# A change to a kernel

A Trainium2 kernel in raw Bass. Each change is traced through the code before it is run; then its result is given, and at the end why.

## The inputs

From the reference program:

~~~python
kernel_name = 'mk_xattn_ffn_d1_seqx_r4_1bff6b'
~~~

The reference program's inputs, by name, type and shape:

~~~text
x: float32 [4, 512, 512]
ctx_2048: float32 [4, 512, 512]
L0_xattn_Wq: float32 [512, 512]
L0_xattn_Wk: float32 [512, 512]
L0_xattn_Wv: float32 [512, 512]
L0_ffn_Wr: float32 [512, 7]
L0_ffn_br: float32 [7]
L0_ffn_gate_bias: float32 [7]
L0_ffn_Wup: float32 [7, 512, 512]
L0_ffn_bup: float32 [7, 512]
L0_ffn_Wgate: float32 [7, 512, 512]
L0_ffn_bgate: float32 [7, 512]
L0_ffn_Wdown: float32 [7, 512, 512]
L0_ffn_bdown: float32 [7, 512]
L0_ffn_Wsu: float32 [512, 512]
L0_ffn_bsu: float32 [512]
L0_ffn_Wsg: float32 [512, 512]
L0_ffn_bsg: float32 [512]
L0_ffn_Wsd: float32 [512, 512]
L0_ffn_bsd: float32 [512]
~~~

## The kernel

This version passes the check below. Parts that the changes do not touch are left out, as marked.

~~~python
from contextlib import ExitStack
import concourse.bass as bass
from concourse import mybir
FP32 = mybir.dt.float32
FP32R = mybir.dt.float32r
ALU = mybir.AluOpType
ACT = mybir.ActivationFunctionType
# ... lines 8 to 14 stand in the diff
    CTX = ctx_t.shape[3]
    DC = D // P
    HD = 16
    TILES = TOKENS // P
    BT = SEQ // P
    MT = CTX // P
    GROUPS = D // P
    HEADS = D // HD
    QUADS = 4
    UNITS = BATCH * GROUPS
    STEPS = 2 * MT
# ... lines 26 to 31 stand in the diff
            return ctx.enter_context(nc.semaphore(name))
        def sb(name, shape, dt=FP32):
            return ctx.enter_context(nc.sbuf_tensor(name, shape, dt))
        def asb(name, shape, dt=FP32):
# ... lines 36 to 41 left out
        w_raw = sb("w_raw", [P, 3, DC, D])
        x_sb = sb("x_sb", [P, TILES, D])
        ident = sb("ident", [P, P])
        raw_loaded = [sem(f"raw_loaded{m}") for m in range(3)]
# ... lines 46 to 71 left out
        xn = asb("xn", [P, 4, D])
# ... lines 73 to 90 left out
        ones_set, zeros_set, y_filled = sem("ones_set"), sem("zeros_set"), sem("y_filled")
# ... lines 92 to 104 left out
        passed = sem("passed")
# ... lines 106 to 112 left out
        def uses(bank):
            order = {"a": [("k", 0), ("k", 1)], "b": [("q", 0), ("q", 1), ("v", 0, 2)],
                     "tr": [("sum_k", 0), ("sum_q", 0), ("sum_q", 1)]}[bank]
            for u in range(UNITS):
                b, g, more, behind = batch_of(u)
                ahead = u + 2 < UNITS
# ... lines 119 to 138 left out
        def _(pool):
# ... lines 140 to 150 left out
            at = blocks[:].rearrange("p (a n) -> p a n", n=HD)
# ... lines 152 to 168 left out
        def _(sp):
# ... lines 170 to 172 left out
            for t in range(BT):
                sp.dma_start(x_sb[:, t, :], x_v[:, t, :]).then_inc(x_first[t], 16)
# ... lines 175 to 183 left out
            sp.dma_start(brt[:], bcast(b_router, ER)).then_inc(r_loaded, 16)
            sp.dma_start(gbt[:], bcast(gate_bias, ER)).then_inc(r_loaded, 16)
            sp.dma_start(x_sb[:, BT:, :], x_v[:, BT:, :]).then_inc(x_rest, 16)
# ... lines 187 to 195 stand in the diff
                    load_context(b + 1)
                else:
                    sp.dma_start(w_raw[:, 2], w_all[0, :, 2]).then_inc(raw_loaded[2], 16)
                    sp.wait_ge(b_ready, B_AT["q", UNITS - 1] + 1)
                    for m in range(2):
                        sp.dma_start(w_raw[:, m], w_all[0, :, m]).then_inc(raw_loaded[m], 16)
# ... lines 202 to 210 stand in the diff
        def _(pe):
            used = {"a": 0, "b": 0, "tr": 0}
            def begin(bank, at, use, free):
                assert at[use] == used[bank], (bank, use)
                used[bank] += 1
                if at[use]:
                    pe.wait_ge(free, at[use])
            def scored(u, s):
# ... lines 219 to 226 left out
                for part in (k_hi, k_lo):
                    for j in range(QUADS):
                        rows = slice(32 * j, 32 * j + 32)
# ... lines 230 to 233 left out
            def weighed(t):
# ... lines 235 to 242 left out
                for j in range(QUADS):
                    head = g * (P // HD) + 2 * j + ab
# ... lines 245 to 248 left out
            def three(at, stat, mov, first, last):
                for a, b in ((0, 0), (0, 1), (1, 0)):
                    ins = nc.tensor.matmul(at, stat[a], mov[b], start=(first and a + b == 0), stop=(last and a == 1),
# ... lines 252 to 302 left out
            def norm_transposes(b, i):
                if i:
                    begin("tr", TR_AT, ("t", b, i), tr_free)
                    at, ready = tr, tr_ready
                else:
                    begin("a", A_AT, ("t", b, i), a_free)
                    at, ready = bank_a, a_ready
# ... lines 310 to 546 left out
        def _(dve):
# ... lines 548 to 550 left out
            def done(ins):
                steps[0] += 1
                ins.then_inc(dve_step, 1)
                dve.wait_ge(dve_step, steps[0])
# ... lines 555 to 606 left out
            def norm_low(b, i):
                high = BT + 3 * (b - 1) + (1, 2, 0, 3)[i]
                if i:
                    take_tr(("t", b, i))
                    done(xt_low(tr[:], i, high))
                    dve.sem_inc(tr_free)
                else:
                    dve.wait_ge(a_ready, A_AT["t", b, i] + 1)
                    done(xt_low(bank_a[:], i, high))
                    dve.sem_inc(a_free)
                dve.sem_inc(xt_split)
            def norm_both(b, i):
# ... lines 619 to 622 left out
                dve.sem_inc(tr_free)
                dve.sem_inc(xt_split)
# ... lines 625 to 631 stand in the diff
                t = tile_of(b, i)
                nc.vector.tensor_tensor(gate[:, t:t + 2, :], tr[:, 0:2 * ER].rearrange("p (t e) -> p t e", e=ER),
                                        brt[:].unsqueeze(1).to_broadcast([P, 2, ER]), ALU.add).then_inc(tr_free, 1)
            def v_out(b, mt):
# ... lines 636 to 642 left out
                dve.sem_inc(free)
                dve.sem_inc(v_ready)
            def sums_q(u):
                take_tr(("sum_q", u))
                done(nc.vector.tensor_scalar(ssq[:], tr[:], HD * RMS_EPS, None, ALU.add))
                dve.sem_inc(tr_free)
                dve.sem_inc(ssq_ready)
# ... lines 650 to 690 left out
            def finalize(u, ab):
# ... lines 692 to 698 left out
                xs = x_sb[:, b * BT:(b + 1) * BT, g * P:(g + 1) * P]\
                    .rearrange("p t (j h d) -> p t j h d", h=2, d=HD)[:, :, :, ab, :]
                done(nc.vector.tensor_tensor(xs, xs, o_n[:], ALU.add))
            def step(u, s):
                b, g, more, behind = batch_of(u)
# ... lines 704 to 811 left out
            done(nc.vector.tensor_reduce(lower[:], blocks[:].rearrange("p (j n) -> p j n", n=32)[:, :, HD],
                                         axis=AX.X, op=ALU.add))
# ... lines 814 to 839 left out
                for s in range(STEPS):
                    step(u, s)
# ... lines 842 to 859 stand in the diff
        g_hi, g_lo = sb("g_hi", [P, DC, TS], FP32R), sb("g_lo", [P, DC, TS], FP32R)
        y_sb = sb("y_sb", [P, 2, D])
        whole = [P, TILES, ER]
        biased, key = sb("biased", whole), sb("key", whole)
        picked = sb("picked", [P, TILES + 1, ER])
        hot = sb("hot", [P, 2, TILES, ER])
        order, top = sb("order", [P, ER]), sb("top", [P, TILES])
        prob = sb("prob", [P, 2, TILES])
        before = sb("before", [P, P])
        ones = sb("ones", [P, P])
# ... lines 870 to 887 stand in the diff
        y_v = y_ps[:].rearrange("p j a n -> p j (a n)")
        b_loaded = [sem("b_loaded0"), sem("b_loaded1")]
        var_ready, rstd_ready, gates_read = sem("var_ready"), sem("rstd_ready"), sem("gates_read")
        t2_ready, t2_done, gate_part, sel_ready, exp_ready = (
            sem(n) for n in ("t2_ready", "t2_done", "gate_part", "sel_ready", "exp_ready"))
        iota_set, before_set, picked_ready, window_ready, window_read = (
            sem(n) for n in ("iota_set", "before_set", "picked_ready", "window_ready", "window_read"))
        start_ready, hots_ready, table_ready, index_ready = (
            sem(n) for n in ("start_ready", "hots_ready", "table_ready", "index_ready"))
        xg_first = sem("xg_first")
        xg_loaded, xt_ready, xh_done, xl_done = (sem(n) for n in ("xg_loaded", "xt_ready", "xh_done", "xl_done"))
        u_ready, uh_done, ul_done, z_ready, s_done = (
# ... lines 900 to 908 stand in the diff
            engine.wait_ge(start_ready, 1)
            def start_of(e):
                at = start_i[0:1, e:e + 1] if isinstance(e, int) else start_i[0:1, bass.ds(e, 1)]
                return engine.value_load(at, min_val=0, max_val=MOST)
            def expert(j, par, nth, first, end):
                head(j, par, nth, first + NA)
                if first_tile is not None:
# ... lines 916 to 922 stand in the diff
                expert(pair * 2 + 2, 0, pair + 1, s1, s2)
            s0, s1 = start_of(ER - 1), start_of(ER)
            expert(ER, 1, ER // 2, s0, s1)
            return s1
        @block2.sync
        def _(sp):
            def load_weights(j):
                for m in range(3):
                    sp.dma_start(w_raw[:, m], w_all[bass.ds(j, 1), :, m].rearrange("a p c n -> p (a c) n"))\
                      .then_inc(raw_loaded[m], 16)
            def load_biases(j, par):
                sp.dma_start(b_ug[:, par], b_up_gate[bass.ds(j, 1)].rearrange("a p m c -> p (a m) c"))\
# ... lines 935 to 978 stand in the diff
                    nc.gpsimd.indirect_dma_start(
# ... lines 980 to 989 stand in the diff
                                    pattern=[[1, P]], channel_multiplier=-1).then_inc(before_set, 1)
            for n in range(1, NA):
                rows(n)
# ... lines 993 to 1016 stand in the diff
                pe.wait_ge(n2_ready, TILES - BT + t + 1)
# ... lines 1018 to 1025 left out
            def gates(t):
                pe.wait_ge(t2_done, t + 1)
                place = (s_sb, g_sb)[t % 2]
                at = z_ps[:, 0].rearrange("p a n -> p (a n)")[:, t * ER:(t + 1) * ER]
# ... lines 1030 to 1032 left out
            def three(out_ps, stat, mov, first, last):
                for a, b in ((0, 0), (0, 1), (1, 0)):
                    ins = nc.tensor.matmul(out_ps, stat[a], mov[b], start=(first and a + b == 0),
                                           stop=(last and a == 1), skip_group_check=True)
                return ins
            def x_transposes(n):
                if isinstance(n, int) and n == 0:
                    pe.wait_ge(xg_first, 32)
                else:
                    pe.wait_ge(xg_loaded, n * 32)
                for b in range(2):
                    for a in range(2):
                        c = 2 * b + a
                        for h in range(2):
                            last = nc.tensor.transpose(xt_ps[:, b, a, h * P:(h + 1) * P],
                                                       xg[:, h, c * P:(c + 1) * P], ident[:])
                    last.then_inc(xt_ready, 1)
            def prefixes():
                pe.wait_ge(picked_ready, 1)
                pe.wait_ge(before_set, 2)
                at = xt_ps[:, 0].rearrange("p a n -> p (a n)")[:, 0:(TILES + 1) * ER]\
# ... lines 1054 to 1059 left out
                last.then_inc(window_ready, 1)
                pe.wait_ge(window_read, 1)
            def table_part(w):
                pe.wait_ge(hots_ready, w + 1)
                at = xt_ps[:, 0].rearrange("p a n -> p (a n)")[:, 0:COLS]
                for i in range(PART):
# ... lines 1066 to 1074 stand in the diff
                if ahead:
                    ahead()
                for b in range(2):
                    if not known or n:
                        pe.wait_ge(g_done, n * 4 + (2 * b - 2))
                    if known and n == 0 and b == 0:
                        pe.wait_ge(lo_done, 1)
                    for c in range(DC):
                        for a in range(2):
                            cols = slice((2 * b + a) * P, (2 * b + a + 1) * P)
                            last = three(u_ps[:, b, a, :], (w[:, 0, 0, c, cols], w[:, 1, 0, c, cols]),
                                         (x_hi[:, c, :], x_lo[:, c, :]), c == 0 and a == 0, c == DC - 1)
# ... lines 1087 to 1094 stand in the diff
                    if not known or n:
                        pe.wait_ge(s_done, n * 4 + (2 * b - 2))
                    else:
                        pe.wait_ge(gates_read, 1)
                    for c in range(DC):
                        if b == 0:
                            pe.wait_ge(ul_done, n * 4 + (c + 1))
                        for a in range(2):
                            cols = slice((2 * b + a) * P, (2 * b + a + 1) * P)
# ... lines 1104 to 1112 stand in the diff
                    pe.wait_ge(lo_done, 3)
                for c in range(DC):
                    pe.wait_ge(gl_done, n * 4 + (c + 1))
                    for h in range(2):
                        rows = slice(h * P, (h + 1) * P)
# ... lines 1118 to 1127 left out
            x_transposes(0)
            tile(0, 0, behind_up=last_gates)
# ... lines 1130 to 1143 stand in the diff
                act.wait_ge(raw_loaded[m], j * 16 + 16)
                nc.scalar.activation(w_sb[:, par, 0, m], w_raw[:, m], ACT.Copy).then_inc(hi_done, 1)
            def x_high(n):
# ... lines 1147 to 1153 stand in the diff
                        c = 2 * b + a
# ... lines 1155 to 1162 stand in the diff
                    act.wait_ge(z_ready, n * 2 + (b + 1))
                    if not isinstance(n, int) or n:
                        act.wait_ge(g_done, n * 4)
                    for a in range(2):
# ... lines 1167 to 1174 stand in the diff
                return lambda: [split(j, par, m) for m in ms]
            def choice_exp():
                act.wait_ge(sel_ready, 1)
                nc.scalar.activation(prob[:], prob[:], ACT.Exp).then_inc(exp_ready, 1)
            split(0, 0, 0)
            x_high(0)
            split(0, 0, 1)
            split(0, 0, 2)
            act.wait_ge(b_loaded[0], 32)
# ... lines 1184 to 1202 stand in the diff
            def done(ins):
                steps[0] += 1
                ins.then_inc(dve2, 1)
                dve.wait_ge(dve2, steps[0])
            def split(j, par, m):
                dve.wait_ge(hi_done, j * 3 + (m + 1))
                nc.vector.tensor_tensor(w_sb[:, par, 1, m], w_raw[:, m], w_sb[:, par, 0, m].bitcast(FP32),
                                        ALU.subtract).then_inc(lo_done, 1)
            def splits(j, par, ms):
                return lambda: [split(j, par, m) for m in ms]
            def x_low(n):
                for b in range(2):
                    dve.wait_ge(xh_done, n * 2 + (b + 1))
                    two = slice(2 * b, 2 * b + 2)
                    nc.vector.tensor_tensor(x_lo[:, two, :], xt_ps[:, b], x_hi[:, two, :].bitcast(FP32), ALU.subtract)\
                      .then_inc(xl_done, 1)
# ... lines 1219 to 1226 left out
            def norm(t):
                nc.vector.tensor_scalar(y_sb[:, t % 2, :], x_sb[:, last_batch + t, :], mv2[:, t, 0:1],
                                        rsqrt[:, 0, t:t + 1], ALU.subtract, ALU.mult).then_inc(n2_ready, 1)
# ... lines 1230 to 1232 left out
            def last_gates():
                for t in range(BT):
# ... lines 1235 to 1237 left out
                    place = (s_sb, g_sb)[t % 2]
                    nc.vector.tensor_copy(place[:, :, 0:P], xt_ps[:, t % 2].rearrange("p a (h n) -> p (a h) n", n=P))\
                      .then_inc(t2_done, 1)
                    if t + 2 < BT:
                        dve.wait_ge(n2_stored[t % 2], 16 * (TILES // 2 - 1))
                        norm(t + 2)
                dve.wait_ge(gate_part, BT)
                gates = z_ps[:, 0].rearrange("p a n -> p (a n)")[:, 0:BT * ER].rearrange("p (t e) -> p t e", e=ER)
                nc.vector.tensor_tensor(gate[:, last_batch:, :], gates, brt[:].unsqueeze(1)
                                        .to_broadcast([P, BT, ER]), ALU.add).then_inc(gates_read, 1)
# ... lines 1248 to 1257 stand in the diff
                done(nc.vector.tensor_reduce(top[:], biased[:], axis=AX.X, op=ALU.max))
                done(nc.vector.tensor_tensor(key[:], biased[:], top[:].unsqueeze(2).to_broadcast(whole), ALU.is_equal))
                done(nc.vector.tensor_tensor(key[:], key[:], order[:].unsqueeze(1).to_broadcast(whole), ALU.mult))
                done(nc.vector.tensor_reduce(top[:], key[:], axis=AX.X, op=ALU.max))
# ... lines 1262 to 1267 left out
            def chosen():
                nc.vector.tensor_tensor(picked[:, 0:TILES, :], hot[:, 0], hot[:, 1], ALU.add).then_inc(picked_ready, 1)
                done(nc.vector.tensor_tensor(top[:], prob[:, 0, :], prob[:, 1, :], ALU.max))
                nc.vector.tensor_tensor(prob[:], prob[:], top[:].unsqueeze(1).to_broadcast(both), ALU.subtract)\
                  .then_inc(sel_ready, 1)
            def probabilities():
                dve.wait_ge(exp_ready, 1)
# ... lines 1275 to 1280 stand in the diff
                                      .rearrange("p (t e) -> p t e", e=ER)).then_inc(window_read, 1)
            def starts():
                dve.wait_ge(window_read, 1)
                done(nc.vector.tensor_scalar(tiles_i[:], prefix[:, TILES, :], float(TS - 1), None, ALU.add))
# ... lines 1285 to 1291 left out
            def positions():
                slots = prefix[:, 0:TILES, :]
                done(nc.vector.scalar_tensor_tensor(slots, start_f[:, 0:ER].unsqueeze(1).to_broadcast(whole),
                                                    float(TS), slots, ALU.mult, ALU.add))
# ... lines 1296 to 1340 stand in the diff
                    for a in range(2):
                        c = 2 * b + a
                        nc.vector.scalar_tensor_tensor(u_lo[:, c, :], u_ps[:, b, a, :], bias[:, c:c + 1],
                                                       u_hi[:, c, :].bitcast(FP32), ALU.add, ALU.subtract)\
# ... lines 1345 to 1352 stand in the diff
                    b, a = divmod(c, 2)
                    dve.wait_ge(s_done, n * 4 + (c + 1))
                    nc.vector.scalar_tensor_tensor(g_sb[:, c, :], u_ps[:, b, a, :], bias[:, c:c + 1],
                                                   s_sb[:, c, :], ALU.add, ALU.mult).then_inc(g_done, 1)
                    dve.wait_ge(g_done, n * 4 + (c + 1))
                    nc.vector.tensor_copy(g_hi[:, c, :], g_sb[:, c, :]).then_inc(gh_done, 1)
# ... lines 1359 to 1379 stand in the diff
            def stored():
                for par in range(2):
                    dve.wait_ge(n2_stored[par], 16 * TILES // 2)
            tile(0, 0, x_tile=0, before_x=last_gates, during_z=steps_of(lambda: split(0, 0, 2), begin_choice),
# ... lines 1384 to 1416 stand in the diff
    from concourse.bass_utils import run_bass_kernel_spmd
    nc = bacc.Bacc("TRN2", target_bir_lowering=False, num_devices=1, dynamic_dma_scratch_size=8192)
# ... lines 1419 to 1428 left out
    b = np.stack([np.concatenate([f[s][None], f[r], f[s][None]]) for r, s in (("bup", "bsu"), ("bgate", "bsg"))],
                 axis=1)
    arrays = {
# ... lines 1432 to 1442 left out
    }
    arrays = {k: np.ascontiguousarray(v) for k, v in arrays.items()}
# ... lines 1445 to 1453 stand in the diff
~~~

## The check

Each version is built for the chip and then run in the instruction-level simulator with its race detector on. The run must end, and the outputs must be finite and agree with the reference within bounds. A version can fail by a data race, a semaphore race, a deadlock, NaN or inf, wrong values, a read of memory that it has not written, or a refusal by the build. The simulator fills memory that was never written with NaN and refuses most reads of bytes that still belong to an earlier tile. The race detector takes semaphore waits and drains, with what follows from them, as order. Queue order serves between TensorE's matmuls and transposes, except in the row-tile case below; on another engine it does not order a compute instruction's write after an earlier compute instruction's read, whatever the distance. It also counts as data races, when nothing orders them, two engines on one PSUM bank and 32-partition quadrant, reads included; two matmuls from different row tiles of one tiling mode into one bank and quadrant; and two Pool instructions in which different Q7 cores both read or both write the same 16 partitions, the cores being counted from each operand's start partition. A wait on an engine's compute instruction covers its earlier compute instructions. Most reads of SBUF or PSUM bytes last written under another tensor's name are refused, padding included.

## Change 1, to the kernel above

~~~diff
--- before.py
+++ after.py
@@ -8,7 +8,7 @@
 AX = mybir.AxisListType
 P = 128
 def moe_layer(nc, x, ctx_t, wq_t, wk_t, wv_t, w_all, b_up_gate, b_down, w_router, b_router, gate_bias, xn_dram,
-              y_dram, out):
+              out):
     TOKENS, D = x.shape
     BATCH = ctx_t.shape[0]
     SEQ = TOKENS // BATCH
@@ -26,6 +26,7 @@
     ER = w_router.shape[2]
     LN_EPS, RMS_EPS = 1e-5, 1e-6
     EARLY = 2
+    WIDE = xn_dram.shape[1]
     with ExitStack() as ctx:
         att = ExitStack()
         def sem(name):
@@ -187,9 +188,10 @@
             sp.wait_ge(ctx_split, MT)
             load_context(1)
             sp.wait_ge(zeros_set, 1)
-            fill = y_dram[2 * TOKENS:, :].rearrange("(s p) d -> p s d", p=P)
             zeros = xt2[:, 1].rearrange("p c n -> p (c n)").unsqueeze(1)
-            sp.dma_start(fill, zeros.to_broadcast([P, fill.shape[1], D])).then_inc(y_filled, 16)
+            for rows, width in ((xn_dram, D), (out, D), (xn_dram[:, D:], WIDE - D)):
+                spare = rows[TOKENS:, 0:width].rearrange("(s p) d -> p s d", p=P)
+                sp.dma_start(spare, zeros[:, :, 0:width].to_broadcast([P, 2, width])).then_inc(y_filled, 16)
             for b in range(1, BATCH):
                 sp.wait_ge(ctx_split, (b + 1) * MT)
                 if b + 1 < BATCH:
@@ -202,9 +204,9 @@
                 for i in range(BT):
                     t = tile_of(b - 1, i)
                     sp.wait_ge(n2_ready, t + 1)
-                    sp.dma_start(xn_dram.rearrange("(t p) d -> p t d", p=P)[:, t, :], xn[:, 2 + i % 2, :])\
+                    sp.dma_start(xn_dram.rearrange("(t p) d -> p t d", p=P)[:, t, 0:D], xn[:, 2 + i % 2, :])\
                       .then_inc(n2_stored[i % 2], 16)
-            sp.wait_ge(y_filled, 16)
+            sp.wait_ge(y_filled, 48)
             for par in range(2):
                 sp.wait_ge(n2_stored[par], 16 * (TILES - BT) // 2)
         @block.tensor
@@ -625,7 +627,7 @@
             def norm2_out(b, i):
                 take_tr(("l", b, i))
                 if i == 1 and b == 0:
-                    dve.wait_ge(y_filled, 16)
+                    dve.wait_ge(y_filled, 48)
                 nc.vector.tensor_copy(xt2[:, i % 2], tr[:].rearrange("p (c n) -> p c n", c=DC)).then_inc(tr_free, 1)
             def gates_out(b, i):
                 take_tr(("gates", b, i))
@@ -842,18 +844,16 @@
             finalize(UNITS - 1, 1)
         att.close()
         TS = 2 * P
-        NS = TOKENS // TS
-        NA = 5
-        NB = NS - NA
+        NA = TOKENS // TS
         MOST = 2 * TOKENS // TS + ER
-        COLS = 2 * (MOST + NB)
-        PART = (2 * TILES + 2 * NB) // 2
-        RUNS = [(0, PART), (PART, 2 * TILES), (2 * TILES + 2 * NA, 3 * TILES)]
+        COLS = 2 * (MOST + 2)
+        PART = TILES
         FP16, INT32 = mybir.dt.float16, mybir.dt.int32
         w_sb = sb("w_sb", [P, 2, 2, 3, DC, D], FP32R)
         b_ug = sb("b_ug", [P, 2, 2, DC])
         bd = sb("bd", [P, 2, D])
-        xg = sb("xg", [P, 2, D])
+        xg = sb("xg", [P, 2, WIDE])
+        dense, row_next, row_now = sb("dense", [P, TILES, WIDE - D]), sb("row_next", [P, 2, ER]), sb("row_now", [P, 2, ER])
         x_hi, x_lo = sb("x_hi", [P, DC, TS], FP32R), sb("x_lo", [P, DC, TS], FP32R)
         u_hi, u_lo = sb("u_hi", [P, DC, TS], FP32R), sb("u_lo", [P, DC, TS], FP32R)
         s_sb, g_sb = sb("s_sb", [P, DC, TS]), sb("g_sb", [P, DC, TS])
@@ -870,18 +870,17 @@
         prefix = sb("prefix", [P, TILES + 1, ER])
         tiles_i, tiles_f = sb("tiles_i", [P, ER], INT32), sb("tiles_f", [P, ER])
         start_f, start_i = sb("start_f", [P, ER + 1]), sb("start_i", [P, ER + 1], INT32)
-        pos_f, pos_i = sb("pos_f", [P, 3, TILES]), sb("pos_i", [P, 3, TILES], INT32)
-        col_i, col_f = sb("col_i", [P, 3, TILES], INT32), sb("col_f", [P, 3, TILES])
-        row_f = sb("row_f", [P, 3, TILES])
+        pos_f, pos_i = sb("pos_f", [P, 2, TILES]), sb("pos_i", [P, 2, TILES], INT32)
+        col_i, col_f = sb("col_i", [P, 2, TILES], INT32), sb("col_f", [P, 2, TILES])
+        row_f = sb("row_f", [P, 2, TILES])
         iota_f = sb("iota_f", [P, P])
-        token = sb("token", [P, 3, TILES])
+        token = sb("token", [P, 2, TILES])
         hot_row, hot_col = sb("hot_row", [P, 2 * PART, P], FP16), sb("hot_col", [P, PART, COLS], FP16)
         iota_i = hot_row[:, 0:2, :].rearrange("p a n -> p (a n)").bitcast(INT32)
-        token_i = hot_row[:, 2, :].bitcast(INT32)[:, 0:3 * TILES].rearrange("p (k t) -> p k t", t=TILES)
-        table_f, table = sb("table_f", [P, COLS]), sb("table", [P, COLS], INT32)
-        index = sb("index", [P, 2], INT32)
-        yg = w_raw[:].rearrange("p m c n -> p (m c) n")
-        RING = 3 * DC
+        token_i = hot_row[:, 2, :].bitcast(INT32)[:, 0:2 * TILES].rearrange("p (k t) -> p k t", t=TILES)
+        spare_i = hot_row[:, 3, :].bitcast(INT32)[:, 0:COLS]
+        table_f, spare_f, table = sb("table_f", [P, COLS]), sb("spare_f", [P, COLS]), sb("table", [P, COLS], INT32)
+        index, target = sb("index", [P, 2], INT32), sb("target", [P, 2], INT32)
         def two_banks(name):
             return ctx.enter_context(nc.psum_tensor(name, [P, 2, 2, TS], FP32))
         xt_ps, u_ps, z_ps, y_ps = two_banks("xt_ps"), two_banks("u_ps"), two_banks("z_ps"), two_banks("y_ps")
@@ -900,9 +899,9 @@
             sem(n) for n in ("u_ready", "uh_done", "ul_done", "z_ready", "s_done"))
         g_done, gh_done, gl_done, y_ready, y_done = (
             sem(n) for n in ("g_done", "gh_done", "gl_done", "y_ready", "y_done"))
-        y_stored, hi_done, lo_done = (
-            sem(n) for n in ("y_stored", "hi_done", "lo_done"))
-        yg_loaded = [sem(f"yg_loaded{i}") for i in range(RING)]
+        y_scaled, y_stored, hi_done, lo_done = (sem(n) for n in ("y_scaled", "y_stored", "hi_done", "lo_done"))
+        row_saved, row_moved, dense_ready, dense_stored, target_ready = (
+            sem(n) for n in ("row_saved", "row_moved", "dense_ready", "dense_stored", "target_ready"))
         added, out_stored, dve2 = sem("added"), sem("out_stored"), sem("dve2")
         block2 = ctx.enter_context(nc.Block())
         def routed(engine, head, tile, first_tile=None):
@@ -916,7 +915,7 @@
                     first_tile(j, first + NA, par)
                     first = first + 1
                 with engine.Fori(first, end) as i:
-                    tile(i + NA, par)
+                    tile(i + NA, par, j)
             with engine.Fori(0, ER // 2) as pair:
                 s0, s1, s2 = start_of(pair * 2), start_of(pair * 2 + 1), start_of(pair * 2 + 2)
                 expert(pair * 2 + 1, 1, pair, s0, s1)
@@ -935,44 +934,51 @@
                   .then_inc(b_loaded[par], 16)
                 sp.dma_start(bd[:, par, :], b_down[bass.ds(j, 1), :].to_broadcast([P, D])).then_inc(b_loaded[par], 16)
             for h in range(2):
-                sp.dma_start(xg[:, h, :], xn_dram.rearrange("(t p) d -> p t d", p=P)[:, h, :]).then_inc(xg_first, 16)
+                sp.dma_start(xg[:, h, 0:D], xn_dram.rearrange("(t p) d -> p t d", p=P)[:, h, 0:D]).then_inc(xg_first, 16)
             load_biases(0, 0)
             load_biases(1, 1)
             for t in range(TILES - BT, TILES):
                 sp.wait_ge(n2_ready, t + 1)
-                sp.dma_start(xn_dram.rearrange("(t p) d -> p t d", p=P)[:, t, :], y_sb[:, t % 2, :])\
+                sp.dma_start(xn_dram.rearrange("(t p) d -> p t d", p=P)[:, t, 0:D], y_sb[:, t % 2, :])\
                   .then_inc(n2_stored[t % 2], 16)
             sp.wait_ge(lo_done, 3)
             load_weights(1)
             sp.wait_ge(lo_done, 6)
             load_weights(2)
+            for t in range(2 * NA):
+                sp.wait_ge(added, t + 1)
+                sp.dma_start(out.rearrange("(t p) d -> p t d", p=P)[:, t, :], x_sb[:, t, :]).then_inc(out_stored, 16)
+                if t == 5:
+                    sp.wait_ge(dense_ready, 1)
+                    sp.dma_start(xn_dram[0:TOKENS, D:].rearrange("(t p) e -> p t e", p=P), dense[:])\
+                      .then_inc(dense_stored, 16)
             def head(j, par, nth, first):
                 sp.wait_ge(y_done, first * 2)
                 load_biases(j + 1, 1 - par)
                 if not isinstance(j, int):
                     sp.wait_ge(lo_done, j * 3 + 6)
                     load_weights(j + 2)
-            def tile(n, par):
-                for h in range(2):
-                    sp.wait_ge(y_done, n * 2 + h + 1)
-                    sp.dma_start(y_dram.rearrange("(s p) d -> p s d", p=P)[:, bass.ds((n - NA) * 2 + h, 1), :],
-                                 y_sb[:, h:h + 1, :]).then_inc(y_stored, 16)
-            routed(sp, head, tile)
-            for t in range(TILES):
-                sp.wait_ge(added, 2 * t + 2 if t < TILES - 2 else 2 * TILES + (t - (TILES - 3)))
-                sp.dma_start(out.rearrange("(t p) d -> p t d", p=P)[:, t, :], x_sb[:, t, :]).then_inc(out_stored, 16)
+            total = routed(sp, head, lambda n, par, j: None)
+            for m in range(3):
+                sp.wait_ge(raw_loaded[m], 16 * (ER + 2))
             sp.wait_ge(out_stored, 16 * TILES)
+            sp.wait_ge(y_stored, total * 32 + 32)
+            sp.sem_inc(passed)
         @block2.gpsimd
         def _(pool):
             def rows(n):
                 pool.wait_ge(xt_ready, 2 * n)
                 for h in range(2):
-                    pool.dma_start(xg[:, h, :], xn_dram.rearrange("(t p) d -> p t d", p=P)[:, 2 * n + h, :])\
+                    pool.dma_start(xg[:, h, 0:D], xn_dram.rearrange("(t p) d -> p t d", p=P)[:, 2 * n + h, 0:D])\
                         .then_inc(xg_loaded, 16)
             def gather(n):
                 pool.wait_ge(xt_ready, n * 2)
-                pool.wait_ge(table_ready, 1)
-                nc.gpsimd.tensor_copy(index[:], table[:, bass.ds((n - NA) * 2, 2)]).then_inc(index_ready, 1)
+                if isinstance(n, int):
+                    pool.wait_ge(table_ready, 1)
+                    pool.wait_ge(dense_stored, 16)
+                else:
+                    pool.wait_ge(row_saved, n - NA)
+                nc.gpsimd.tensor_copy(index[:], table[:, bass.ds((n - NA + 1) * 2, 2)]).then_inc(index_ready, 1)
                 pool.wait_ge(index_ready, n - NA + 1)
                 pool.sem_inc(passed)
                 for h in range(2):
@@ -980,10 +986,24 @@
                         out=xg[:, h, :], out_offset=None, in_=xn_dram,
                         in_offset=bass.IndirectOffsetOnAxis(ap=index[:, h:h + 1].bitcast(mybir.dt.uint32), axis=0),
                         ).then_inc(xg_loaded, 16)
+            def scatter(n):
+                nc.gpsimd.tensor_copy(target[:], table[:, bass.ds((n - NA + 1) * 2, 2)]).then_inc(target_ready, 1)
+                pool.wait_ge(target_ready, n - NA + 2)
+                pool.sem_inc(passed)
+                for h in range(2):
+                    pool.wait_ge(y_scaled, (n - NA + 1) * 2 + (h + 1))
+                    pool.sem_inc(passed)
+                    nc.gpsimd.indirect_dma_start(
+                        out=out, in_=y_sb[:, h, :], in_offset=None, compute_op=ALU.add,
+                        out_offset=bass.IndirectOffsetOnAxis(ap=target[:, h:h + 1].bitcast(mybir.dt.uint32), axis=0),
+                        ).then_inc(y_stored, 16)
+                pool.wait_ge(y_stored, (n - NA + 2) * 32)
+                pool.sem_inc(passed)
             pool.wait_ge(var_ready, 1)
             nc.gpsimd.tensor_tensor(rsqrt[:, 0, 0:BT], mean_sq[:, 0, 0:BT], power[:, 0:BT], ALU.pow).then_inc(rstd_ready, 1)
             nc.gpsimd.iota(iota_i, [[1, P]], base=0, channel_multiplier=0).then_inc(iota_set, 1)
-            nc.gpsimd.iota(token_i, [[0, 3], [P, TILES]], base=0, channel_multiplier=1).then_inc(iota_set, 1)
+            nc.gpsimd.iota(token_i, [[0, 2], [P, TILES]], base=1, channel_multiplier=1).then_inc(iota_set, 1)
+            nc.gpsimd.iota(spare_i, [[0, COLS // 2], [P, 2]], base=TOKENS + 1, channel_multiplier=1).then_inc(iota_set, 1)
             nc.gpsimd.memset(ones[:], 1.0).then_inc(before_set, 1)
             pool.wait_ge(before_set, 1)
             nc.gpsimd.affine_select(out=before[:], in_=ones[:], compare_op=ALU.is_gt, fill=0.0, base=0,
@@ -993,24 +1013,12 @@
             for par in range(2):
                 pool.wait_ge(n2_stored[par], 16 * TILES // 2)
             gather(NA)
-            total = routed(pool, lambda j, par, nth, first: None, lambda n, par: gather(n + 1))
-            def result(m):
-                if m >= RING:
-                    pool.wait_ge(added, m - RING + 1)
-                nc.gpsimd.indirect_dma_start(
-                    out=yg[:, m % RING, :], out_offset=None, in_=y_dram,
-                    in_offset=bass.IndirectOffsetOnAxis(
-                        ap=pos_i[:, m % 2, m // 2:m // 2 + 1].bitcast(mybir.dt.uint32), axis=0),
-                    ).then_inc(yg_loaded[m % RING], 16)
-            gather(total + NA + 1)
-            pool.wait_ge(y_stored, total * 32)
-            pool.sem_inc(passed)
-            pool.wait_ge(lo_done, 3 * (ER + 2))
-            for m in range(10):
-                result(m)
-            gather(total + NA + 2)
-            for m in range(10, 2 * TILES):
-                result(m)
+            def turn(n, par, j):
+                gather(n + 1)
+                pool.wait_ge(out_stored, 16 * TILES)
+                scatter(n - 1)
+            total = routed(pool, lambda j, par, nth, first: None, turn)
+            scatter(total + NA - 1)
         @block2.tensor
         def _(pe):
             def norm_transposes(t):
@@ -1066,9 +1074,8 @@
                     last = nc.tensor.matmul(at, hot_row[:, w * PART + i, :], hot_col[:, i, :],
                                             start=(i == 0), stop=(i == PART - 1))
                 last.then_inc(window_ready, 1)
-                if w == 0:
-                    pe.wait_ge(window_read, w + 2)
-            def tile(n, par, ahead=None, behind_up=None, late_x=False, more=True):
+                pe.wait_ge(window_read, w + 2)
+            def tile(n, par, j=0, ahead=None, behind_up=None):
                 w = w_sb[:, par]
                 known = isinstance(n, int)
                 pe.wait_ge(xl_done, n * 2 + 2)
@@ -1087,8 +1094,7 @@
                     last.then_inc(u_ready, 1)
                 if behind_up:
                     behind_up()
-                if more and not late_x:
-                    x_transposes(n + 1)
+                x_transposes(n + 1)
                 if known and n == 0:
                     pe.wait_ge(lo_done, 2)
                 for b in range(2):
@@ -1104,9 +1110,6 @@
                             last = three(z_ps[:, b, a, :], (w[:, 0, 1, c, cols], w[:, 1, 1, c, cols]),
                                          (u_hi[:, c, :], u_lo[:, c, :]), c == 0 and a == 0, c == DC - 1)
                     last.then_inc(z_ready, 1)
-                if late_x:
-                    pe.wait_ge(window_read, 3)
-                    x_transposes(n + 1)
                 if not known or n:
                     pe.wait_ge(y_done, n * 2)
                 else:
@@ -1130,14 +1133,13 @@
             tile(1, 0, behind_up=prefixes)
             tile(2, 0)
             tile(3, 0, behind_up=lambda: table_part(0))
-            tile(4, 0, ahead=lambda: table_part(1), late_x=True)
+            tile(4, 0, behind_up=lambda: table_part(1))
+            for n in range(5, NA):
+                tile(n, 0)
             def head(j, par, nth, first):
                 pe.wait_ge(lo_done, j * 3 + 3)
                 pe.sem_inc(passed)
-            total = routed(pe, head, tile)
-            pe.wait_ge(lo_done, 3 * (ER + 2))
-            for jj in range(NB):
-                tile(total + (NA + jj), 0, more=jj < NB - 1)
+            routed(pe, head, tile)
         @block2.scalar
         def _(act):
             def split(j, par, m):
@@ -1147,7 +1149,7 @@
                 for b in range(2):
                     act.wait_ge(xt_ready, n * 2 + (b + 1))
                     nc.scalar.activation(x_hi[:, 2 * b:2 * b + 2, :], xt_ps[:, b], ACT.Copy).then_inc(xh_done, 1)
-            def tile(n, par, more=True, during_z=None, during_y=None, late_x=False):
+            def tile(n, par, j=0, during_z=None, during_y=None):
                 for b in range(2):
                     act.wait_ge(u_ready, n * 2 + (b + 1))
                     for a in range(2):
@@ -1155,8 +1157,7 @@
                         last = nc.scalar.activation(u_hi[:, c, :], u_ps[:, b, a, :], ACT.Identity,
                                                     bias=b_ug[:, par, 0, c:c + 1])
                     last.then_inc(uh_done, 1)
-                if more and not late_x:
-                    x_high(n + 1)
+                x_high(n + 1)
                 if during_z:
                     during_z()
                 for b in range(2):
@@ -1167,8 +1168,6 @@
                         c = 2 * b + a
                         nc.scalar.activation(s_sb[:, c, :], z_ps[:, b, a, :], ACT.Silu,
                                              bias=b_ug[:, par, 1, c:c + 1]).then_inc(s_done, 1)
-                if late_x:
-                    x_high(n + 1)
                 if during_y:
                     during_y()
             def splits(j, par, ms):
@@ -1184,19 +1183,19 @@
             tile(0, 0)
             tile(1, 0, during_z=choice_exp, during_y=splits(1, 1, [0]))
             tile(2, 0, during_y=splits(1, 1, [1, 2]))
-            tile(3, 0)
-            tile(4, 0, late_x=True)
+            for n in range(3, NA):
+                tile(n, 0)
             def head(j, par, nth, first):
                 act.wait_ge(b_loaded[par], nth * 32 + 32)
             def first_tile(j, n, par):
                 def one():
                     act.wait_ge(y_ready, n * 2)
                     split(j + 1, 1 - par, 0)
-                tile(n, par, during_z=one, during_y=splits(j + 1, 1 - par, [1, 2]))
-            total = routed(act, head, tile, first_tile)
-            act.wait_ge(b_loaded[0], 32 * (ER // 2 + 2))
-            for jj in range(NB):
-                tile(total + (NA + jj), 0, more=jj < NB - 1)
+                if isinstance(j, int):
+                    tile(n, par)
+                else:
+                    tile(n, par, during_z=one, during_y=splits(j + 1, 1 - par, [1, 2]))
+            routed(act, head, tile, first_tile)
         @block2.vector
         def _(dve):
             steps = [0]
@@ -1248,10 +1247,12 @@
             def begin_choice():
                 for e in range(ER):
                     nc.vector.memset(order[:, e:e + 1], float(ER - e))
-                dve.wait_ge(iota_set, 2)
+                dve.wait_ge(iota_set, 3)
                 done(nc.vector.tensor_copy(iota_f[:], iota_i))
                 done(nc.vector.tensor_copy(token[:], token_i))
+                done(nc.vector.tensor_copy(spare_f[:], spare_i))
                 nc.vector.memset(picked[:, TILES:, :], 0.0)
+                nc.vector.memset(dense[:, :, ER:], 0.0)
                 dve.wait_ge(gates_read, 1)
                 done(nc.vector.tensor_tensor(biased[:], gate[:], gbt[:].unsqueeze(1).to_broadcast(whole), ALU.add))
             def choose(k):
@@ -1275,6 +1276,10 @@
                 done(nc.vector.tensor_tensor(top[:], prob[:, 0, :], prob[:, 1, :], ALU.add))
                 done(nc.vector.reciprocal(top[:], top[:]))
                 done(nc.vector.tensor_tensor(prob[:], prob[:], top[:].unsqueeze(1).to_broadcast(both), ALU.mult))
+                for k, at in enumerate((dense[:, :, 0:ER], key[:])):
+                    done(nc.vector.tensor_tensor(at, hot[:, k], prob[:, k, :].unsqueeze(2).to_broadcast(whole),
+                                                 ALU.mult))
+                nc.vector.tensor_tensor(dense[:, :, 0:ER], dense[:, :, 0:ER], key[:], ALU.add).then_inc(dense_ready, 1)
             def prefixes_out():
                 dve.wait_ge(window_ready, 1)
                 nc.vector.tensor_copy(prefix[:], xt_ps[:, 0].rearrange("p a n -> p (a n)")[:, 0:(TILES + 1) * ER]
@@ -1296,45 +1301,38 @@
                 for k in range(2):
                     done(nc.vector.tensor_tensor(key[:], hot[:, k], slots, ALU.mult))
                     done(nc.vector.tensor_reduce(pos_f[:, k, :], key[:], axis=AX.X, op=ALU.add))
-                done(nc.vector.tensor_scalar(top[:, 0:1], start_f[:, ER:], float(TS), float(-TS * NA), ALU.mult, ALU.add))
-                done(nc.vector.tensor_scalar(pos_f[:, 2, :], token[:, 2, :], top[:, 0:1], None, ALU.add))
+                done(nc.vector.tensor_scalar(pos_f[:], pos_f[:], float(TS), None, ALU.add))
                 done(nc.vector.tensor_copy(pos_i[:], pos_f[:]))
                 done(nc.vector.tensor_scalar(col_i[:], pos_i[:], 7, None, ALU.arith_shift_right))
                 done(nc.vector.tensor_copy(col_f[:], col_i[:]))
                 done(nc.vector.scalar_tensor_tensor(row_f[:], col_f[:], float(-P), pos_f[:], ALU.mult, ALU.add))
-            def run_of(i):
-                begin, end = RUNS[i]
-                at = begin if i < 2 else 2 * TILES
-                return slice(begin, end), slice(at, at + end - begin), end - begin
             def hot_rows(i):
-                pairs, at, n = run_of(i)
-                place = row_f[:].rearrange("p k t -> p (k t)")[:, pairs]
-                nc.vector.tensor_tensor(hot_row[:, at, :], iota_f[:].unsqueeze(1).to_broadcast([P, n, P]),
-                                        place.unsqueeze(2).to_broadcast([P, n, P]), ALU.is_equal)
+                nc.vector.tensor_tensor(hot_row[:, i * PART:(i + 1) * PART, :],
+                                        iota_f[:].unsqueeze(1).to_broadcast([P, PART, P]),
+                                        row_f[:, i].unsqueeze(2).to_broadcast([P, PART, P]), ALU.is_equal)
             def hot_cols(i):
-                pairs, at, n = run_of(i)
+                wide = [P, PART, COLS]
                 if i:
-                    at = slice(at.start - PART, at.stop - PART)
-                wide = [P, n, COLS]
-                place = col_f[:].rearrange("p k t -> p (k t)")[:, pairs]
-                number = token[:].rearrange("p k t -> p (k t)")[:, pairs]
-                done(nc.vector.tensor_tensor(hot_col[:, at, :], iota_f[:, 0:COLS].unsqueeze(1).to_broadcast(wide),
-                                             place.unsqueeze(2).to_broadcast(wide), ALU.is_equal))
-                last = nc.vector.tensor_tensor(hot_col[:, at, :], hot_col[:, at, :],
-                                               number.unsqueeze(2).to_broadcast(wide), ALU.mult)
-                if i != 1:
-                    last.then_inc(hots_ready, 1)
+                    dve.wait_ge(window_ready, 2)
+                done(nc.vector.tensor_tensor(hot_col[:], iota_f[:, 0:COLS].unsqueeze(1).to_broadcast(wide),
+                                             col_f[:, i].unsqueeze(2).to_broadcast(wide), ALU.is_equal))
+                nc.vector.tensor_tensor(hot_col[:], hot_col[:], token[:, i].unsqueeze(2).to_broadcast(wide), ALU.mult)\
+                  .then_inc(hots_ready, 1)
             def table_out(w):
                 dve.wait_ge(window_ready, w + 2)
                 part = xt_ps[:, 0].rearrange("p a n -> p (a n)")[:, 0:COLS]
                 if w == 0:
                     nc.vector.tensor_copy(table_f[:], part).then_inc(window_read, 1)
-                else:
-                    nc.vector.tensor_tensor(table[:], table_f[:], part, ALU.add).then_inc(window_read, 1)
                     dve.wait_ge(window_read, w + 2)
-                    nc.vector.memset(top[:, 0:1], 0.0).then_inc(table_ready, 1)
-            def tile(n, par, more=True, x_tile=None, before_x=None, during_z=None, during_y=None, late_x=False,
-                     last=False):
+                else:
+                    nc.vector.tensor_tensor(table_f[:], table_f[:], part, ALU.add).then_inc(window_read, 1)
+                    dve.wait_ge(window_read, w + 2)
+                    empty = iota_f[:, 0:COLS]
+                    done(nc.vector.tensor_scalar(empty, table_f[:], 0.0, None, ALU.is_equal))
+                    done(nc.vector.tensor_tensor(empty, empty, spare_f[:], ALU.mult))
+                    nc.vector.scalar_tensor_tensor(table[:], table_f[:], -1.0, empty, ALU.add, ALU.add)\
+                      .then_inc(table_ready, 1)
+            def tile(n, par, j=0, x_tile=None, before_x=None, during_z=None, during_y=None):
                 bias = b_ug[:, par, 0]
                 for b in range(2):
                     dve.wait_ge(uh_done, n * 2 + (b + 1))
@@ -1345,8 +1343,9 @@
                           .then_inc(ul_done, 1)
                 if before_x:
                     before_x()
-                if more and not late_x:
-                    x_low(n + 1)
+                x_low(n + 1)
+                if x_tile is None or n == NA - 1:
+                    nc.vector.tensor_copy(row_next[:], xg[:, :, D:D + ER]).then_inc(row_saved, 1)
                 if during_z:
                     during_z()
                 for c in range(DC):
@@ -1359,21 +1358,34 @@
                     dve.wait_ge(gh_done, n * 4 + (c + 1))
                     nc.vector.tensor_tensor(g_lo[:, c, :], g_sb[:, c, :], g_hi[:, c, :].bitcast(FP32),
                                             ALU.subtract).then_inc(gl_done, 1)
-                if late_x:
-                    x_low(n + 1)
                 if during_y:
                     during_y()
+                if x_tile is None:
+                    dve.wait_ge(y_stored, (n - NA + 1) * 32)
+                    dve.sem_inc(passed)
                 for h in range(2):
                     dve.wait_ge(y_ready, n * 2 + (h + 1))
-                    if x_tile is None and h == 0:
-                        dve.wait_ge(y_stored, (n - NA) * 32)
-                    nc.vector.tensor_tensor(y_sb[:, h, :], y_v[:, h, :], bd[:, par, :], ALU.add).then_inc(y_done, 1)
+                    at = y_sb[:, h, :]
+                    nc.vector.tensor_tensor(at, y_v[:, h, :], bd[:, par, :], ALU.add).then_inc(y_done, 1)
+                    dve.wait_ge(y_done, n * 2 + (h + 1))
                     if x_tile is not None:
-                        dve.wait_ge(y_done, n * 2 + (h + 1))
-                        at = x_sb[:, x_tile + h, :]
-                        ins = nc.vector.tensor_tensor(at, at, y_sb[:, h, :], ALU.add)
-                        if last:
-                            ins.then_inc(added, 1)
+                        xs = x_sb[:, x_tile + h, :]
+                        nc.vector.tensor_tensor(xs, xs, at, ALU.add).then_inc(added, 1)
+                    else:
+                        share = row_now[:, h, bass.ds(j - 1, 1)] if not isinstance(j, int) else row_now[:, h, j - 1:j]
+                        nc.vector.tensor_scalar(at, at, share, None, ALU.mult).then_inc(y_scaled, 1)
+                if x_tile is None or n == NA - 1:
+                    dve.wait_ge(row_saved, n - NA + 2)
+                    if x_tile is None:
+                        dve.wait_ge(y_scaled, (n - NA + 2) * 2)
+                    else:
+                        dve.wait_ge(added, 2 * NA)
+                    nc.vector.tensor_copy(row_now[:], row_next[:]).then_inc(row_moved, 1)
+                    if x_tile is not None:
+                        dve.sem_inc(y_scaled)
+                        dve.sem_inc(y_scaled)
+                    dve.wait_ge(row_moved, n - NA + 2)
+                    dve.sem_inc(passed)
             def steps_of(*parts):
                 return lambda: [part() for part in parts]
             dve.wait_ge(b_loaded[0], 32)
@@ -1384,33 +1396,20 @@
                  during_y=steps_of(lambda: choose(0), lambda: choose(1), chosen, stored))
             tile(1, 0, x_tile=2, before_x=prefixes_out, during_z=probabilities, during_y=steps_of(starts, positions))
             tile(2, 0, x_tile=4, during_z=lambda: hot_rows(0), during_y=steps_of(lambda: hot_cols(0), lambda: hot_rows(1)))
-            tile(3, 0, x_tile=6, before_x=lambda: table_out(0),
-                 during_z=steps_of(lambda: hot_cols(1), lambda: hot_rows(2)),
-                 during_y=steps_of(lambda: hot_cols(2), splits(1, 1, [0])))
-            table_out(1)
-            tile(4, 0, x_tile=8, during_z=splits(1, 1, [1]), during_y=splits(1, 1, [2]), late_x=True)
+            tile(3, 0, x_tile=6, before_x=lambda: table_out(0), during_y=steps_of(lambda: hot_cols(1)))
+            tile(4, 0, x_tile=8, before_x=lambda: table_out(1), during_z=splits(1, 1, [0]), during_y=splits(1, 1, [1]))
+            tile(5, 0, x_tile=10, during_y=splits(1, 1, [2]))
+            for n in range(6, NA):
+                tile(n, 0, x_tile=2 * n)
             def head(j, par, nth, first):
                 dve.wait_ge(b_loaded[par], nth * 32 + 32)
                 dve.sem_inc(passed)
             def first_tile(j, n, par):
-                tile(n, par, during_y=splits(j + 1, 1 - par, range(3)))
-            total = routed(dve, head, tile, first_tile)
-            dve.wait_ge(b_loaded[0], 32 * (ER // 2 + 2))
-            dve.wait_ge(y_stored, total * 32)
-            def add(t):
-                for k in range(2):
-                    m = 2 * t + k
-                    dve.wait_ge(yg_loaded[m % RING], 16 * (m // RING + 1))
-                    if k:
-                        dve.wait_ge(added, m)
-                    nc.vector.scalar_tensor_tensor(x_sb[:, t, :], yg[:, m % RING, :], prob[:, k, t:t + 1], x_sb[:, t, :],
-                                                   ALU.mult, ALU.add).then_inc(added, 1)
-            def adds(*tiles):
-                return lambda: [add(t) for t in tiles]
-            tile(total + NA, 0, x_tile=2 * NA, during_z=adds(0), during_y=adds(1, 2, 3, 4))
-            tile(total + (NA + 1), 0, x_tile=2 * (NA + 1), during_z=adds(5, 6), during_y=adds(7, 8, 9, 10))
-            tile(total + (NA + 2), 0, more=False, x_tile=2 * (NA + 2), during_z=adds(11, 12),
-                 during_y=adds(13, 14, 15), last=True)
+                if isinstance(j, int):
+                    tile(n, par, j)
+                else:
+                    tile(n, par, j, during_y=splits(j + 1, 1 - par, range(3)))
+            routed(dve, head, tile, first_tile)
 def kernel(**inputs):
     import numpy as np
     import concourse.bacc as bacc
@@ -1445,9 +1444,8 @@
     args = [nc.dram_tensor(k, v.shape, mybir.dt.from_np(v.dtype), kind="ExternalInput").ap()
             for k, v in arrays.items()]
     n = arrays["x"].shape[0]
-    args.append(nc.dram_tensor("xn_dram", (n, d), FP32, kind="Internal").ap())
-    args.append(nc.dram_tensor("y_dram", (2 * n + 2 * P * f["Wr"].shape[1], d), FP32, kind="Internal").ap())
-    out = nc.dram_tensor("out", arrays["x"].shape, FP32, kind="ExternalOutput").ap()
+    args.append(nc.dram_tensor("xn_dram", (n + 2 * P, d + f["Wr"].shape[1] + 1), FP32, kind="Internal").ap())
+    out = nc.dram_tensor("out", (n + 2 * P, d), FP32, kind="ExternalOutput").ap()
     moe_layer(nc, *args, out)
     r = run_bass_kernel_spmd(nc, [arrays], core_ids=[0])
-    return r.results[0]["out"].reshape(x.shape)
+    return r.results[0]["out"][0:n].reshape(x.shape)
~~~

### Trace

1. Hunks in order.
- Signature, host: `y_dram` goes; `xn_dram` becomes (n+256, D+ER+1), `out` (n+256, D); `WIDE` added.
- SP, block 1: three zero fills on `y_filled`, waits 16→48; `xn` stores sliced `0:D`.
- Constants: `NA` 5→`TOKENS // TS`; old `RUNS` and tiles 0..15 give TILES=16, so NA=8, PART=16, `COLS = 2*(MOST+2)`.
- SBUF: `xg` widened; new `dense`, `row_next`, `row_now`, `spare_i`, `spare_f`, `target`; `pos`, `col`, `row`, `token` shrink to 2 planes; `yg` goes.
- Semaphores: `y_scaled`, `row_saved`, `row_moved`, `dense_ready`, `dense_stored`, `target_ready` in; `yg_loaded` out.
- `routed`: passes `j` to `tile`.
- SP, block 2: `out` stores and the `dense` store come before `routed`; new tail waits.
- Pool: `gather` rewaited, `scatter` with accumulate, third iota, `turn`.
- PE, ACT: eight shared tiles, `late_x` and tail tiles gone, `table_part` always waits; ACT's `first_tile` skips splits for integer `j`.
- DVE: `dense`, table, `tile` rewritten; `add` removed.

2. Fills. Spare rows of `xn_dram` columns 0:D, spare rows of `out`, spare rows of `xn_dram` columns D:WIDE: disjoint, 3×16=48, both waits are 48. The third reads `zeros[:, :, 0:width]`, inside the zeroed row. SP's wait on 48 ends block 1, so the spare rows are defined before any gather.

3. Splits and weights. DVE `lo_done`: expert 0 gives 3, tiles 4, 4, 5 give 6. SP loads weights 0, 1, 2, then j+2 for non-integer j; with even ER those are j=1..ER-1 (pair loop: `pair*2+1`, and `pair*2+2`). The old constant `3 * (ER + 2)` shows experts 0..ER+1 were split, and `ER // 2` pairs with a final `expert(ER, ...)` fit an odd ER: width ER+1 of `dense` agrees with padding an odd ER. Then non-integer j runs 1..ER-1, loads reach ER+1, count ER+2 per `raw_loaded[m]`, matching `16 * (ER + 2)`. The last load is no longer split, only waited for by SP. It overwrites `w_raw` after `lo_done >= 3j+6` with j=ER-1, which covers the split of expert ER. Consistent.

4. Early `out` stores. `added` counts x_sb adds only, t+1 after tile t. Each store reads `x_sb[:, t]` after its add. 16 stores share `out_stored`; every wait uses the full 256. At t=5 `dense_ready` was raised in tile 1. No cycle.

5. `dense`. `memset(dense[:, :, ER:])` has no increment, but later `done` waits on DVE cover it, and `dense_ready` comes later still. `key` is rewritten in `probabilities` after `done` steps and `exp_ready`, which follows `sel_ready`. The final add reads `key` with increment `dense_ready`, which DVE never waits on. `positions` then writes `key` in tile 1's `during_y`. Between lie `dve.wait_ge(g_done, ...)` waits on later DVE instructions, covering the earlier read. Closed.

6. Table in PSUM. PE tile 3: up matmuls, `table_part(0)` (waits `hots_ready` 1 from DVE tile 2), writes `xt_ps[:, 0]` after `xl_done >= 2n+2`, waits `window_read` 2, then transposes. DVE `table_out(0)` sits in `before_x` of tile 3. `hot_cols(1)` waits `window_ready` 2 before overwriting `hot_col`. Tile 4: `hots_ready` 2 comes from DVE tile 3's `during_y`; `window_read` 3 from `table_out(1)` before `x_low(5)`. `empty` overwrites `iota_f`, last read by `hot_cols(1)` and covered by the `window_read` wait. `spare_i` aliases `hot_row[:, 3]`, 64 int32; COLS = 36+2·ER fits for ER ≤ 14, and is copied out before `hot_rows`. Values: token+1−1 for filled slots, TOKENS+1+p−1 for empty ones in even columns and P more in odd columns; positions shift by TS, gather column `(n-NA+1)*2` gives 2 for n=8. Agreed.

7. `row_next` copy against the gather. DVE tile 7 reads `xg[:, :, D:D+ER]` after `x_low(8)`, which follows `xh_done`, `xt_ready`, and PE's `xg_loaded >= 8*32`: written by `gather(8)`. `row_saved`=1. `gather(9)` has non-integer n, waits `row_saved >= 1`. Closed. `gather(8)` waits `xt_ready` 16 and `dense_stored`. The next write of `row_next` follows the `row_moved` wait. `row_now` is rewritten after `y_scaled >= (n-NA+2)*2`: two from tile 7's `sem_inc`, two per routed tile, 4 at n=8.

8. `index`. The copy overwrites `index` read by the previous gather's DMAs; `xt_ready >= 2n` follows PE's wait on `xg_loaded`. For `gather(n+1)`, `xt_ready >= 2n+2` means x_transposes(n) done, which waited for gather(n). Ordered.

9. First scatter. `turn(8)`: `gather(9)`, `out_stored` 256, `scatter(7)`: table columns 0:2, all empty, so spare rows; `target_ready >= 1`; `y_scaled >= 1, 2`. These come from `dve.sem_inc` after the `added >= 16` wait, so `y_sb` reads by the adds and writes are complete. Then `y_stored >= 32`. DVE tile 8 waits `y_stored >= 32` before writing `y_sb`. Does DVE tile 8 need `gather(9)` first? Yes, via `x_low(9)`, and it precedes the scatter. `turn(9)`: `gather(10)` waits `xt_ready` 20 and `row_saved` 2, both reached in tile 8; `scatter(8)` waits `y_scaled` 3, 4. DVE tile 9 needs `gather(10)`, issued first. Last: `scatter(total+7)` brings `y_stored` to (total+1)·32, SP's wait. No deadlock.

10. The two scatter DMAs. h=0 and h=1 both have `out=out`, the whole tensor, with `compute_op=ALU.add`, and nothing between them but a `y_scaled` wait, which DVE raises. The Trainium skill, "DMA: Bandwidth & Descriptors", states that an accumulating DMA beside another access of the same bytes loses writes, and that indices in one DMA must be unique. Actual rows: within a tile of one expert each token appears once; empty slots map to TOKENS+p for h=0 and TOKENS+128+p for h=1. The rows are disjoint and unique. Across tiles `y_stored >= (n-NA+2)*32` separates them. By bytes touched there is no race. Whether the detector tracks indexed rows or the whole `out` pattern is not shown, and the Trainium skill does not say; the verdict goes by the bytes.

11. Semaphore `y_scaled`. Tile 7's two `sem_inc` come right after issuing the `row_now` copy, unrelated to the scatter. All increments come from DVE, and the next ones follow `y_stored >= 32`, hence Pool's waits on 1 and 2. `y_stored` waits are all at totals with no later DMA in flight: the next scatter issues after Pool's own wait and after `y_scaled`, which follows DVE's wait. Clean.

12. `y_sb` in shared tiles. Tile n+1's write of `y_sb[:, h]` follows tile n's add that read it; `g_done` self-waits of tile n+1 cover that. PE's `y_done >= n*2` still guards `y_ps`. `target` is rewritten after `y_stored` is waited. `bd` reload after `y_done >= first*2` is unchanged.

13. Values. Empty slots gather zero rows with zero share, finite. The over-fetched `gather(total+8)` uses column 2·total+2 < COLS, feeds the last transposes, which PE waits for. `share` is column j−1 of the gathered row, matching the expert. SBUF growth is about 2 KiB, in `hot_col` shrinking terms partly offset; the total cannot be formed.

14. Weighing. Counts, aliases and waits all close. The riskiest new access is the pair of accumulating scatters into `out`, closed by `spare_i`'s pattern `[P, 2]` giving disjoint rows and by `pool.wait_ge(y_stored, (n - NA + 2) * 32)`. A data-race report there is the remaining risk. The forecast is a pass.

Verdict before the run: it passes the check (chance of passing: 62 in 100).

### Result

The version failed with a semaphore race.

~~~text
SemaphoreRace: The program ends on core 0 but no engine of the core is ordered after these semaphore increments. Wait for each on core 0 before the program ends (a plain Pool drain also waits for Pool's own DMAs):
  semaphore $164 b_loaded0: SP (I-5813) (incremented it to 144), SP (I-5814) (incremented it to 160)
~~~

## Trying a fix

The message names two SP increments of `b_loaded0`, to 144 and 160, that no engine is ordered after at the end. `load_biases(j, par)` raises `b_loaded[par]` by 32. Parity 0 gets 32 from `load_biases(0, 0)`, 32 per pair from the odd head, and 32 from the last head, `expert(ER, 1, ...)`: 32 * (ER // 2 + 2), so 160 means `ER // 2` is 3. ACT and DVE heads wait at most `nth * 32 + 32` = 128 on it. The change removed their waits on `b_loaded[0], 32 * (ER // 2 + 2)` along with the tail tiles, while SP still loads biases ER + 1. This repair waits for 160. SP's tail already waits for the surplus weights, so it suits; `b_loaded[1]` ends at 128, which the last head waits for.

~~~diff
--- before.py
+++ after.py
@@ -960,4 +960,5 @@
                     load_weights(j + 2)
             total = routed(sp, head, lambda n, par, j: None)
+            sp.wait_ge(b_loaded[0], 32 * (ER // 2 + 2))
             for m in range(3):
                 sp.wait_ge(raw_loaded[m], 16 * (ER + 2))
~~~

The new wait equals the full count of `b_loaded[0]`, 160, so SP is ordered after both named increments. It comes after every bias load has been issued and nothing those loads need follows it, so it cannot deadlock. The surplus bias data is read by nobody. The message lists no other semaphore. The remaining risk is a fault that this report hid: wrong values from the gathered shares. Chance of passing: 77 in 100.

The patched version passed the check.

The run confirms that SP's wait for 160 closes the reported fault; the patched version was not run on a chip. It cures the fault and gives up nothing of the change: SP only waits, in its tail, for a load already issued. Another place to mend is `head`, where `load_biases(j + 1, 1 - par)` could go under `if not isinstance(j, int)` with `load_weights`; no run tested that.

## Why change 1 failed

The rule comes from the message: before the program ends, some engine of the core must be ordered after every DMA's semaphore increment.

In the passing kernel `act.wait_ge(b_loaded[0], 32 * (ER // 2 + 2))` and its twin on DVE, ahead of the tail tiles, protected these loads. The change kept the last load and removed its readers with both waits.

Nothing reads `b_ug[:, 0]` or `bd[:, 0]` after that load, so the output does not depend on it. What a DMA still in flight at the end would do on a chip was not run.

The trace in hindsight. No step counted `b_loaded`, so step 14's "Counts, aliases and waits all close" was false. Step 1 noted "`late_x` and tail tiles gone" and "`add` removed" without listing the waits that went with them. Step 3 saw the pattern for the weights, "The last load is no longer split, only waited for by SP", but did not ask the same of the biases. Step 12 closed with "`bd` reload after `y_done >= first*2` is unchanged", which orders the write after earlier readers and leaves open who waits for its completion. In `head`, `load_weights` is under `if not isinstance(j, int)` and `load_biases` is not, and SP's tail waits named only `raw_loaded`, `out_stored` and `y_stored`.

Step 3's "with even ER those are j=1..ER-1" is false: an even ER would run the loop to j=ER. The range holds for odd ER, here 7. Step 13's "SBUF growth is about 2 KiB" is false too: by the printed shapes the additions come to about 0.9 KiB per partition, while `hot_row`, `hot_col`, the tables and the dropped third planes free about 2.3 KiB. The scatter pair that step 14 called the remaining risk is unchanged in the patched version, which passed.

To carry over. When the last consumers of a prefetching loop are removed, list the waits deleted with them, and for each DMA semaphore compare its final total with the highest wait that remains before the program ends.
